# Rescheduling the per-unit side work of the CIN tower: z2 moved into the shared ecols PSUM bank, h1 split in two, tile preparation and the high-part lead moved

A Trainium2 kernel in raw Bass, reviewed for correctness before it was run.

## The reference

~~~python
import numpy as np
import jax
import jax.numpy as jnp
def _softmax(x, axis=-1):
    return jax.nn.softmax(x, axis=axis)
def _gelu(x):
    return jax.nn.gelu(x, approximate=True)
def _silu(x):
    return jax.nn.silu(x)
def _sigmoid(x):
    return jax.nn.sigmoid(x)
def _layernorm(x, axis=-1, eps=1e-05):
    m = jnp.mean(x, axis=axis, keepdims=True)
    v = jnp.var(x, axis=axis, keepdims=True)
    return (x - m) / jnp.sqrt(v + eps)
def _scatter_add(tgt, idx, src, axis=0):
    return tgt.at[idx].add(src)
def _segment_sum(src, seg, n):
    return jax.ops.segment_sum(src, seg, n)
kernel_name = 'mk_dlrm_tower_d1_rec_r8_594f99'
def setup_inputs(seed: int=0):
    np.random.seed(seed)
    _w = jnp.asarray
    def _rec_inputs():
        import jax
        import jax.numpy as jnp
        _tk = jax.random.key(seed)
        dense_ctx = jax.random.normal(jax.random.fold_in(_tk, 190), (1024, 16), jnp.float32)
        ids = jnp.stack([jax.random.randint(jax.random.fold_in(_tk, 200 + f), (1024,), 0, v, jnp.int32) for f, v in enumerate([125000, 125000, 1000, 1250, 125000, 1250, 12500, 1000, 125000, 12500, 125000, 1250, 1250, 125000, 1000, 12500, 1000, 12500, 12500, 1000, 1000, 125000, 12500, 125000, 12500, 125000, 1000, 125000, 1250, 12500, 12500, 1000, 1000, 12500, 1250, 125000, 1250, 12500, 1250])], axis=1)
        tbl_0 = 0.05 * jax.random.normal(jax.random.fold_in(_tk, 500 + 0), (125000, 16), jnp.float32)
        tbl_1 = 0.05 * jax.random.normal(jax.random.fold_in(_tk, 500 + 1), (125000, 16), jnp.float32)
        tbl_2 = 0.05 * jax.random.normal(jax.random.fold_in(_tk, 500 + 2), (1000, 16), jnp.float32)
        tbl_3 = 0.05 * jax.random.normal(jax.random.fold_in(_tk, 500 + 3), (1250, 16), jnp.float32)
        tbl_4 = 0.05 * jax.random.normal(jax.random.fold_in(_tk, 500 + 4), (125000, 16), jnp.float32)
        tbl_5 = 0.05 * jax.random.normal(jax.random.fold_in(_tk, 500 + 5), (1250, 16), jnp.float32)
        tbl_6 = 0.05 * jax.random.normal(jax.random.fold_in(_tk, 500 + 6), (12500, 16), jnp.float32)
        tbl_7 = 0.05 * jax.random.normal(jax.random.fold_in(_tk, 500 + 7), (1000, 16), jnp.float32)
        tbl_8 = 0.05 * jax.random.normal(jax.random.fold_in(_tk, 500 + 8), (125000, 16), jnp.float32)
        tbl_9 = 0.05 * jax.random.normal(jax.random.fold_in(_tk, 500 + 9), (12500, 16), jnp.float32)
        tbl_10 = 0.05 * jax.random.normal(jax.random.fold_in(_tk, 500 + 10), (125000, 16), jnp.float32)
        tbl_11 = 0.05 * jax.random.normal(jax.random.fold_in(_tk, 500 + 11), (1250, 16), jnp.float32)
        tbl_12 = 0.05 * jax.random.normal(jax.random.fold_in(_tk, 500 + 12), (1250, 16), jnp.float32)
        tbl_13 = 0.05 * jax.random.normal(jax.random.fold_in(_tk, 500 + 13), (125000, 16), jnp.float32)
        tbl_14 = 0.05 * jax.random.normal(jax.random.fold_in(_tk, 500 + 14), (1000, 16), jnp.float32)
        tbl_15 = 0.05 * jax.random.normal(jax.random.fold_in(_tk, 500 + 15), (12500, 16), jnp.float32)
        tbl_16 = 0.05 * jax.random.normal(jax.random.fold_in(_tk, 500 + 16), (1000, 16), jnp.float32)
        tbl_17 = 0.05 * jax.random.normal(jax.random.fold_in(_tk, 500 + 17), (12500, 16), jnp.float32)
        tbl_18 = 0.05 * jax.random.normal(jax.random.fold_in(_tk, 500 + 18), (12500, 16), jnp.float32)
        tbl_19 = 0.05 * jax.random.normal(jax.random.fold_in(_tk, 500 + 19), (1000, 16), jnp.float32)
        tbl_20 = 0.05 * jax.random.normal(jax.random.fold_in(_tk, 500 + 20), (1000, 16), jnp.float32)
        tbl_21 = 0.05 * jax.random.normal(jax.random.fold_in(_tk, 500 + 21), (125000, 16), jnp.float32)
        tbl_22 = 0.05 * jax.random.normal(jax.random.fold_in(_tk, 500 + 22), (12500, 16), jnp.float32)
        tbl_23 = 0.05 * jax.random.normal(jax.random.fold_in(_tk, 500 + 23), (125000, 16), jnp.float32)
        tbl_24 = 0.05 * jax.random.normal(jax.random.fold_in(_tk, 500 + 24), (12500, 16), jnp.float32)
        tbl_25 = 0.05 * jax.random.normal(jax.random.fold_in(_tk, 500 + 25), (125000, 16), jnp.float32)
        tbl_26 = 0.05 * jax.random.normal(jax.random.fold_in(_tk, 500 + 26), (1000, 16), jnp.float32)
        tbl_27 = 0.05 * jax.random.normal(jax.random.fold_in(_tk, 500 + 27), (125000, 16), jnp.float32)
        tbl_28 = 0.05 * jax.random.normal(jax.random.fold_in(_tk, 500 + 28), (1250, 16), jnp.float32)
        tbl_29 = 0.05 * jax.random.normal(jax.random.fold_in(_tk, 500 + 29), (12500, 16), jnp.float32)
        tbl_30 = 0.05 * jax.random.normal(jax.random.fold_in(_tk, 500 + 30), (12500, 16), jnp.float32)
        tbl_31 = 0.05 * jax.random.normal(jax.random.fold_in(_tk, 500 + 31), (1000, 16), jnp.float32)
        tbl_32 = 0.05 * jax.random.normal(jax.random.fold_in(_tk, 500 + 32), (1000, 16), jnp.float32)
        tbl_33 = 0.05 * jax.random.normal(jax.random.fold_in(_tk, 500 + 33), (12500, 16), jnp.float32)
        tbl_34 = 0.05 * jax.random.normal(jax.random.fold_in(_tk, 500 + 34), (1250, 16), jnp.float32)
        tbl_35 = 0.05 * jax.random.normal(jax.random.fold_in(_tk, 500 + 35), (125000, 16), jnp.float32)
        tbl_36 = 0.05 * jax.random.normal(jax.random.fold_in(_tk, 500 + 36), (1250, 16), jnp.float32)
        tbl_37 = 0.05 * jax.random.normal(jax.random.fold_in(_tk, 500 + 37), (12500, 16), jnp.float32)
        tbl_38 = 0.05 * jax.random.normal(jax.random.fold_in(_tk, 500 + 38), (1250, 16), jnp.float32)
        _rk = jax.random.fold_in(_tk, 7)
        W_top1 = 0.0606339 * jax.random.normal(jax.random.fold_in(_tk, 801), (272, 512), jnp.float32)
        W_top2 = 0.0441942 * jax.random.normal(jax.random.fold_in(_tk, 802), (512, 256), jnp.float32)
        W_top3 = 0.0625 * jax.random.normal(jax.random.fold_in(_tk, 803), (256, 1), jnp.float32)
        b_top1 = jnp.zeros((512,), jnp.float32)
        b_top2 = jnp.zeros((256,), jnp.float32)
        return (dense_ctx, ids, tbl_0, tbl_1, tbl_2, tbl_3, tbl_4, tbl_5, tbl_6, tbl_7, tbl_8, tbl_9, tbl_10, tbl_11, tbl_12, tbl_13, tbl_14, tbl_15, tbl_16, tbl_17, tbl_18, tbl_19, tbl_20, tbl_21, tbl_22, tbl_23, tbl_24, tbl_25, tbl_26, tbl_27, tbl_28, tbl_29, tbl_30, tbl_31, tbl_32, tbl_33, tbl_34, tbl_35, tbl_36, tbl_37, tbl_38, W_top1, b_top1, W_top2, b_top2, W_top3)
    dense_ctx, ids, tbl_0, tbl_1, tbl_2, tbl_3, tbl_4, tbl_5, tbl_6, tbl_7, tbl_8, tbl_9, tbl_10, tbl_11, tbl_12, tbl_13, tbl_14, tbl_15, tbl_16, tbl_17, tbl_18, tbl_19, tbl_20, tbl_21, tbl_22, tbl_23, tbl_24, tbl_25, tbl_26, tbl_27, tbl_28, tbl_29, tbl_30, tbl_31, tbl_32, tbl_33, tbl_34, tbl_35, tbl_36, tbl_37, tbl_38, W_top1, b_top1, W_top2, b_top2, W_top3 = _rec_inputs()
    def _L0_rec_setup():
        import jax, jax.numpy as jnp
        import numpy as np
        NUM_FIELD = 39
        CIN_SIZE = [128, 128]
        EMBED_DIM = 16
        BATCH = 256
        key = jax.random.key(seed)
        k1, k2, k3 = jax.random.split(key, 3)
        x_emb = jax.random.normal(k1, (BATCH, NUM_FIELD, EMBED_DIM), dtype=jnp.float32)
        W0 = jax.random.normal(k2, (CIN_SIZE[0], NUM_FIELD * NUM_FIELD), dtype=jnp.float32) * 0.02
        W1 = jax.random.normal(k3, (CIN_SIZE[1], CIN_SIZE[0] * NUM_FIELD), dtype=jnp.float32) * 0.02
        return {'x_emb': x_emb, 'W0': W0, 'W1': W1}
    _L0_rec_all = _L0_rec_setup()
    _L0_rec_in = {k: v for k, v in _L0_rec_all.items() if k in ('W0', 'W1')}
    del _L0_rec_all
    return {'dense_ctx': dense_ctx, 'ids': ids, 'tbl_0': tbl_0, 'tbl_1': tbl_1, 'tbl_2': tbl_2, 'tbl_3': tbl_3, 'tbl_4': tbl_4, 'tbl_5': tbl_5, 'tbl_6': tbl_6, 'tbl_7': tbl_7, 'tbl_8': tbl_8, 'tbl_9': tbl_9, 'tbl_10': tbl_10, 'tbl_11': tbl_11, 'tbl_12': tbl_12, 'tbl_13': tbl_13, 'tbl_14': tbl_14, 'tbl_15': tbl_15, 'tbl_16': tbl_16, 'tbl_17': tbl_17, 'tbl_18': tbl_18, 'tbl_19': tbl_19, 'tbl_20': tbl_20, 'tbl_21': tbl_21, 'tbl_22': tbl_22, 'tbl_23': tbl_23, 'tbl_24': tbl_24, 'tbl_25': tbl_25, 'tbl_26': tbl_26, 'tbl_27': tbl_27, 'tbl_28': tbl_28, 'tbl_29': tbl_29, 'tbl_30': tbl_30, 'tbl_31': tbl_31, 'tbl_32': tbl_32, 'tbl_33': tbl_33, 'tbl_34': tbl_34, 'tbl_35': tbl_35, 'tbl_36': tbl_36, 'tbl_37': tbl_37, 'tbl_38': tbl_38, 'W_top1': W_top1, 'b_top1': b_top1, 'W_top2': W_top2, 'b_top2': b_top2, 'W_top3': W_top3, 'L0_rec_W0': _L0_rec_in['W0'], 'L0_rec_W1': _L0_rec_in['W1']}
def reference(dense_ctx, ids, tbl_0, tbl_1, tbl_2, tbl_3, tbl_4, tbl_5, tbl_6, tbl_7, tbl_8, tbl_9, tbl_10, tbl_11, tbl_12, tbl_13, tbl_14, tbl_15, tbl_16, tbl_17, tbl_18, tbl_19, tbl_20, tbl_21, tbl_22, tbl_23, tbl_24, tbl_25, tbl_26, tbl_27, tbl_28, tbl_29, tbl_30, tbl_31, tbl_32, tbl_33, tbl_34, tbl_35, tbl_36, tbl_37, tbl_38, W_top1, b_top1, W_top2, b_top2, W_top3, L0_rec_W0, L0_rec_W1):
    import jax
    import jax.numpy as jnp
    def _L0_rec_ref(x_emb, W0, W1):
        import jax, jax.numpy as jnp
        import numpy as np
        NUM_FIELD = 39
        CIN_SIZE = [128, 128]
        EMBED_DIM = 16
        BATCH = 256
        B, F, D = x_emb.shape
        x = x_emb
        outs = []
        for W in (W0, W1):
            last = x.shape[1]
            inter = (x[:, :, None, :] * x_emb[:, None, :, :]).reshape(B, last * F, D)
            x = jnp.einsum('bid,hi->bhd', inter, W)
            outs.append(x.sum(axis=-1))
        return jnp.concatenate(outs, axis=-1)
    e = jnp.stack([tbl_0[ids[:, 0]], tbl_1[ids[:, 1]], tbl_2[ids[:, 2]], tbl_3[ids[:, 3]], tbl_4[ids[:, 4]], tbl_5[ids[:, 5]], tbl_6[ids[:, 6]], tbl_7[ids[:, 7]], tbl_8[ids[:, 8]], tbl_9[ids[:, 9]], tbl_10[ids[:, 10]], tbl_11[ids[:, 11]], tbl_12[ids[:, 12]], tbl_13[ids[:, 13]], tbl_14[ids[:, 14]], tbl_15[ids[:, 15]], tbl_16[ids[:, 16]], tbl_17[ids[:, 17]], tbl_18[ids[:, 18]], tbl_19[ids[:, 19]], tbl_20[ids[:, 20]], tbl_21[ids[:, 21]], tbl_22[ids[:, 22]], tbl_23[ids[:, 23]], tbl_24[ids[:, 24]], tbl_25[ids[:, 25]], tbl_26[ids[:, 26]], tbl_27[ids[:, 27]], tbl_28[ids[:, 28]], tbl_29[ids[:, 29]], tbl_30[ids[:, 30]], tbl_31[ids[:, 31]], tbl_32[ids[:, 32]], tbl_33[ids[:, 33]], tbl_34[ids[:, 34]], tbl_35[ids[:, 35]], tbl_36[ids[:, 36]], tbl_37[ids[:, 37]], tbl_38[ids[:, 38]]], axis=1)
    z = _L0_rec_ref(e, L0_rec_W0, L0_rec_W1)
    z = z.reshape(z.shape[0], -1)
    h = jnp.concatenate([z, dense_ctx], axis=1)
    h = jnp.maximum(h @ W_top1 + b_top1, 0.0)
    h = jnp.maximum(h @ W_top2 + b_top2, 0.0)
    y = h @ W_top3
    return y
_drawn_inputs = setup_inputs
def setup_inputs(seed=0):
    import zlib
    import numpy as np
    out = dict(_drawn_inputs(seed))
    spreads = {'b_top1': (0.0, 0.1), 'b_top2': (0.0, 0.1)}
    factors = {'tbl_0': 8.0,
     'tbl_1': 8.0,
     'tbl_2': 8.0,
     'tbl_3': 8.0,
     'tbl_4': 8.0,
     'tbl_5': 8.0,
     'tbl_6': 8.0,
     'tbl_7': 8.0,
     'tbl_8': 8.0,
     'tbl_9': 8.0,
     'tbl_10': 8.0,
     'tbl_11': 8.0,
     'tbl_12': 8.0,
     'tbl_13': 8.0,
     'tbl_14': 8.0,
     'tbl_15': 8.0,
     'tbl_16': 8.0,
     'tbl_17': 8.0,
     'tbl_18': 8.0,
     'tbl_19': 8.0,
     'tbl_20': 8.0,
     'tbl_21': 8.0,
     'tbl_22': 8.0,
     'tbl_23': 8.0,
     'tbl_24': 8.0,
     'tbl_25': 8.0,
     'tbl_26': 8.0,
     'tbl_27': 8.0,
     'tbl_28': 8.0,
     'tbl_29': 8.0,
     'tbl_30': 8.0,
     'tbl_31': 8.0,
     'tbl_32': 8.0,
     'tbl_33': 8.0,
     'tbl_34': 8.0,
     'tbl_35': 8.0,
     'tbl_36': 8.0,
     'tbl_37': 8.0,
     'tbl_38': 8.0,
     'L0_rec_W1': 8.0}
    for name, (base, spread) in spreads.items():
        noise = np.random.default_rng([zlib.crc32(name.encode()), seed]).standard_normal(out[name].shape)
        drawn = base * np.exp(spread * noise) if base else spread * noise
        out[name] = jnp.asarray(drawn.astype(out[name].dtype))
    for name, factor in factors.items():
        out[name] = (out[name] * factor).astype(out[name].dtype)
    return out
~~~

## The kernel before

This version passed the check below.

~~~python
from contextlib import ExitStack
import concourse.bass as bass
import numpy as np
from concourse import mybir
F32 = mybir.dt.float32
F32R = mybir.dt.float32r
BF16 = mybir.dt.bfloat16
I32 = mybir.dt.int32
ALU = mybir.AluOpType
ACT = mybir.ActivationFunctionType
B, FIELDS, D, H = 1024, 39, 16, 128
HID1, HID2 = 512, 256
P = 128
BANK = 512
TILES = B // P
COLS = P * D
SHIFTS = 3
CH = SHIFTS * FIELDS
NCH = -(-(FIELDS // 2 + 1) // SHIFTS)
UNITS = 2 * NCH
HALF = COLS // 2
GRP = P // D
QUARTERS = COLS // BANK
GROUPS = BANK // P
FE = FIELDS + 1
A_AT, E_AT = 0, CH
DT = BANK * 2 // P
KT1, MT1 = 3, HID1 // P
MT2 = HID2 // P
NS, NB, NP, NX = 3, 4, 4, 2
HIGH_LEAD = 3
OWN_LAG = 3
def beside_units():
    work = [("x1t0", 0, 2 * BANK)]
    for q in range(QUARTERS):
        if q + 1 < QUARTERS:
            work += [("ecols", q + 1, P), (f"x1t{q + 1}", 0, 2 * BANK)]
        for g in range(GROUPS):
            if q == QUARTERS - 1 and g < 2:
                work.append((f"turn{g}", 0, DT * P))
            work.append((f"g{q * GROUPS + g}", 0, 4 * GRP * FE))
    work += [(f"a{q}", 0, BANK) for q in range(QUARTERS)]
    work += [("z2", f, 4 * P) for f in range(FIELDS)]
    work += [("h1", m, 4 * KT1 * P) for m in range(MT1)] + [("h2", m, 4 * MT1 * P) for m in range(MT2)]
    work += [("y", 0, 4 * MT2 * P)]
    total, at, units = sum(w for *_, w in work), 0, [[] for _ in range(UNITS)]
    for piece, n, w in work:
        units[(at + w // 2) * UNITS // total].append((piece, n))
        at += w
    return units
BESIDE = beside_units()
LAST_PIECE = {"z2": FIELDS - 1, "h1": MT1 - 1, "h2": MT2 - 1}
PREPARE = ("turn0", "turn1", "a0", "a1", "a2", "a3")
def unit_of(piece, n=0):
    return next(u for u in range(UNITS) if (piece, n) in BESIDE[u])
ECOLS0_AT = UNITS - 5
SPLIT_AT = unit_of("turn0") - 2
def scalar_uses(previous, following):
    pieces = dict.fromkeys(piece for unit in BESIDE for piece, _ in unit if piece != "ecols")
    return [x for x in pieces if (following if x in PREPARE else previous)]
FULL, FINAL = scalar_uses(True, True), scalar_uses(True, False)
assert len(PREPARE) % NS == 0 and len(FULL) % NS == 0 and len(FINAL) % NS == 0
class Step:
    def __init__(self, i, t, kind="full"):
        self.i, self.t = i, t
        self.layer0 = kind != "tail"
        self.previous = kind != "first"
        self.following = kind in ("first", "full")
        self.order = scalar_uses(self.previous, self.following)
        self.before = (len(PREPARE) if kind == "first" else
                       2 * len(PREPARE) + (TILES - 2) * len(FULL) + len(FINAL) if kind == "tail" else
                       i * (2 * len(FULL)) + (2 * len(PREPARE) + (t - 1) * len(FULL)))
    def tile(self, scale, plus):
        return self.i * (2 * scale) + (self.t * scale + plus)
    def count_before(self, use):
        order = FULL if self.layer0 else FINAL
        return self.before + (order.index(use) + 1 - len(order))
    def count(self, use):
        return self.before + (self.order.index(use) + 1)
def slot(s, u, tiles_on=0):
    return ((s.t + tiles_on) * UNITS + u) % NP
class Opening(Step):
    def __init__(self):
        super().__init__(0, -1, "first")
        self.before = 0
def steps(eng, opening, step):
    opening(Opening())
    step(Step(0, 0, "first"))
    with eng.Fori(0, TILES // 2 - 1) as j:
        step(Step(j, 1))
        step(Step(j + 1, 0))
    step(Step(TILES // 2 - 1, 1, "final"))
    step(Step(TILES // 2, 0, "tail"))
def cin_tower(nc, ids, tables, dense_t, w0_ij, w0_ji, w1_t, w_top1, w_top2, w_top3, b_top1, b_top2,
              pick, ident_bf, ident_f, own_rows, out):
    with ExitStack() as ctx:
        def sb(name, shape, dt=F32):
            return ctx.enter_context(nc.sbuf_tensor(name, shape, dt))
        def psum(name, shape):
            return ctx.enter_context(nc.psum_tensor(name, shape, F32))
        def sem(name):
            return ctx.enter_context(nc.semaphore(name))
        pick_sb = sb("pick_sb", [CH, CH + FE], BF16)
        idb = sb("idb", [P, P], BF16)
        idf = sb("idf", [P, P])
        own = sb("own", [P, GRP])
        w0h = sb("w0h", [CH, NCH, H], F32R)
        w0l = sb("w0l", [CH, NCH, H], F32R)
        w1_sb = sb("w1_sb", [H, FIELDS, H])
        wt1 = sb("wt1", [P, KT1, HID1])
        wt2 = sb("wt2", [P, MT1, HID2])
        wt3 = sb("wt3", [P, MT2, P])
        bt1 = sb("bt1", [P, MT1])
        bt2 = sb("bt2", [P, MT2])
        dense_sb = sb("dense_sb", [P, B])
        idx = [sb(f"idx{t}", [P, FIELDS], I32) for t in range(2)]
        emb = [sb(f"emb{t}", [P, FIELDS, D]) for t in range(2)]
        rest = sb("rest", [P, FIELDS, D])
        parts = sb("parts", [P, D, 3, FIELDS], BF16)
        emb_t = [sb(f"emb_t{t}", [CH, P, D], BF16) for t in range(2)]
        opa = [sb(f"opa{t}", [CH, COLS]) for t in range(2)]
        opb = [sb(f"opb{n}", [CH, HALF]) for n in range(NB)]
        prod = [sb(f"prod{n}", [CH, HALF]) for n in range(NP)]
        prod_h = [sb(f"prod_h{n}", [CH, HALF], F32R) for n in range(NP)]
        prod_l = [sb(f"prod_l{n}", [CH, HALF], F32R) for n in range(NP)]
        x1 = sb("x1", [H, COLS])
        x1t = [sb(f"x1t{n}", [P, GROUPS, H]) for n in range(2)]
        ediag = [sb(f"ediag{n}", [P, GROUPS, GRP, FE]) for n in range(2)]
        g_sb = sb("g_sb", [H, FE, P])
        z2 = sb("z2", [H, P])
        h1 = sb("h1", [P, MT1, P])
        h2 = sb("h2", [P, MT2, P])
        y = sb("y", [1, B])
        w0_raw = [prod[n][:, 0:NCH * H].rearrange("p (c h) -> p c h", c=NCH) for n in range(2)]
        w0s = x1[0:CH, 0:NCH * H].rearrange("p (c h) -> p c h", c=NCH)
        x1_ps = psum("x1_ps", [P, COLS])
        s_ps = [psum(f"s_ps{n}", [P, BANK]) for n in range(NS)]
        ecol_ps = psum("ecol_ps", [P, BANK])
        loads = sem("loads")
        pads_ready = sem("pads_ready")
        w0_sum = sem("w0_sum")
        w0_high = sem("w0_high")
        w0_ready = sem("w0_ready")
        idx_ready = [sem(f"idx_ready{t}") for t in range(2)]
        tile_begun = sem("tile_begun")
        gathered = [sem(f"gathered{t}") for t in range(2)]
        part0_ready = sem("part0_ready")
        rest_ready = sem("rest_ready")
        part1_ready = sem("part1_ready")
        part2_ready = sem("part2_ready")
        s_full = sem("s_full")
        s_drained = sem("s_drained")
        a_ready = sem("a_ready")
        b_ready = [sem(f"b_ready{n}") for n in range(NB)]
        multiplied = sem("multiplied")
        high_ready = sem("high_ready")
        low_ready = sem("low_ready")
        unit_done = sem("unit_done")
        x1_ready = sem("x1_ready")
        ecol_full = sem("ecol_full")
        ediag_ready = sem("ediag_ready")
        y_stored = sem("y_stored")
        LOADS = [(pick_sb[:, :], pick.bitcast(BF16)), (idb[:, :], ident_bf.bitcast(BF16)),
                 (w0_raw[0], w0_ij), (w0_raw[1], w0_ji),
                 (idf[:, :], ident_f), (own[:, :], own_rows), (w1_sb[:, :, :], w1_t),
                 (wt2[:, :, :], w_top2.rearrange("(k p) n -> p k n", p=P)),
                 (wt3[:, :, :], w_top3.rearrange("(k p) n -> p k n", p=P)),
                 (bt1[:, :], b_top1), (bt2[:, :], b_top2),
                 (wt1[:, 0:2, :], w_top1[0:2 * P].rearrange("(k p) n -> p k n", p=P)),
                 (wt1[0:D, 2, :], w_top1[2 * P:2 * P + D]), (dense_sb[0:D, :], dense_t)]
        PADDED = 2
        block = ctx.enter_context(nc.Block())
        @block.sync
        def _(sp):
            def opening(_):
                for n, (dst, src) in enumerate(LOADS):
                    if n == len(LOADS) - PADDED:
                        sp.wait_ge(pads_ready, 2)
                    sp.dma_start(dst, src).then_inc(loads, 16)
            def step(s):
                if not s.layer0:
                    return
                for u in range(UNITS):
                    c, half = divmod(u, 2)
                    slot = (s.t * UNITS + u) % NB
                    cols = slice(half * HALF, (half + 1) * HALF)
                    if u == 0:
                        sp.wait_ge(a_ready, s.tile(1, 1))
                    sp.wait_ge(multiplied, s.tile(UNITS, u + 1))
                    for k in range(SHIFTS):
                        shift = SHIFTS * c + k
                        sp.dma_start(opb[slot][k * FIELDS:(k + 1) * FIELDS, :],
                                     opa[s.t][shift:shift + FIELDS, cols]).then_inc(b_ready[slot], 16)
            steps(sp, opening, step)
            tail = Step(TILES // 2, 0, "tail")
            sp.wait_ge(s_drained, tail.count("y") + NS)
            sp.dma_start(out, y[:, :]).then_inc(y_stored, 16)
            sp.wait_ge(y_stored, 16)
        @block.gpsimd
        def _(pool):
            nc.gpsimd.dma_start(idx[0][:, :], ids[0]).then_inc(idx_ready[0], 16)
            with pool.Fori(0, TILES // 2) as j:
                for t in range(2):
                    pool.wait_ge(idx_ready[t], j * 16 + 16)
                    pool.wait_ge(rest_ready, j * 2 + (t + 1))
                    pool.sem_inc(tile_begun, 1)
                    for f in range(FIELDS):
                        nc.gpsimd.indirect_dma_start(emb[t][:, f, :], None, tables[f],
                                                     bass.IndirectOffsetOnAxis(idx[t][:, f:f + 1], 0)
                                                     ).then_inc(gathered[t], 16)
                        if f == FIELDS // 2:
                            pool.wait_ge(rest_ready, j * 2 + (t + 2))
                            pool.sem_inc(tile_begun, 1)
                            nc.gpsimd.dma_start(idx[1 - t][:, :], ids[bass.ds(j * 2 + (t + 1), 1)].rearrange(
                                "a p f -> (a p) f")).then_inc(idx_ready[1 - t], 16)
            pool.wait_ge(idx_ready[0], (TILES // 2 + 1) * 16)
        @block.tensor
        def _(pe):
            def ring(s, use):
                pe.wait_ge(s_drained, s.count(use))
                return s_ps[s.order.index(use) % NS]
            def await_drained(s, use):
                pe.wait_ge(s_drained, s.count(use) + NS)
            def turn(s, half):
                bank = ring(s, f"turn{half}")[:, :].bitcast(BF16)
                if half == 0:
                    for part in (part0_ready, part1_ready, part2_ready):
                        pe.wait_ge(part, s.tile(1, 2))
                for d in range(DT):
                    mm = nc.tensor.transpose(bank[0:CH, d * P:(d + 1) * P],
                                             parts[:, half * DT + d, :, :].rearrange("p a f -> p (a f)"), idb[:, :])
                mm.then_inc(s_full, 1)
            def quarter(t, q):
                return emb_t[t][:, :, :].rearrange("p b d -> p (b d)")[:, q * BANK:(q + 1) * BANK]
            def operand_a(s, q):
                if q == 0:
                    await_drained(s, "turn1")
                nc.tensor.matmul(ring(s, f"a{q}")[0:CH, :], pick_sb[:, A_AT:A_AT + CH], quarter(1 - s.t if s.t >= 0 else 0, q),
                                 start=True, stop=True).then_inc(s_full, 1)
            def unit(s, u):
                c, half = divmod(u, 2)
                pe.wait_ge(low_ready, s.tile(UNITS, u + 1))
                if c == 0:
                    pe.wait_ge(x1_ready, s.tile(NX, half + 1))
                n = slot(s, u)
                passes = ((w0h, prod_h[n]), (w0h, prod_l[n]), (w0l, prod_h[n]))
                for k, (w, x) in enumerate(passes):
                    for q in range(2):
                        mm = nc.tensor.matmul(x1_ps[:, half * HALF + q * BANK:half * HALF + (q + 1) * BANK],
                                              w[:, c, :], x[:, q * BANK:(q + 1) * BANK],
                                              start=(c == 0 and k == 0),
                                              stop=(c == NCH - 1 and k == len(passes) - 1))
                mm.then_inc(unit_done, 1)
            def ecols(s, q):
                t = s.t if q == 0 else 1 - s.t
                pe.wait_ge(ediag_ready, s.tile(QUARTERS, (q or QUARTERS) - QUARTERS + 1))
                for g in range(GROUPS):
                    mm = nc.tensor.matmul(ecol_ps[:, g * FE:(g + 1) * FE], quarter(t, q)[:, g * P:(g + 1) * P],
                                          pick_sb[:, E_AT:E_AT + FE], start=True, stop=True)
                mm.then_inc(ecol_full, 1)
            def x1_turn(s, q):
                pe.wait_ge(x1_ready, s.tile(NX, q // 2 + 1))
                bank = ring(s, f"x1t{q}")
                for g in range(GROUPS):
                    at = (q * GROUPS + g) * P
                    mm = nc.tensor.transpose(bank[:, g * P:(g + 1) * P], x1[:, at:at + P], idf[:, :])
                mm.then_inc(s_full, 1)
            def interact(s, n):
                q, g = divmod(n, GROUPS)
                if g == 0:
                    await_drained(s, f"x1t{q}")
                    pe.wait_ge(ediag_ready, s.tile(QUARTERS, q - QUARTERS + 2))
                nc.tensor.matmul(ring(s, f"g{n}")[:, 0:GRP * FE], x1t[q % 2][:, g, :],
                                 ediag[q % 2][:, g, :, :].rearrange("p b f -> p (b f)"),
                                 start=True, stop=True).then_inc(s_full, 1)
            def layer1(s, f):
                if f == 0:
                    await_drained(s, f"g{QUARTERS * GROUPS - 1}")
                    ring(s, "z2")
                mm = nc.tensor.matmul(s_ps[s.order.index("z2") % NS][:, 0:P], w1_sb[:, f, :], g_sb[:, f, :],
                                      start=(f == 0), stop=(f == FIELDS - 1))
                if f == FIELDS - 1:
                    mm.then_inc(s_full, 1)
            def dense_layer(s, use, needs, w, rows, m, outs):
                if m == 0:
                    await_drained(s, needs)
                    ring(s, use)
                for k, x in enumerate(rows):
                    mm = nc.tensor.matmul(s_ps[s.order.index(use) % NS][:, m * P:(m + 1) * P],
                                          w[:, k, m * P:(m + 1) * P], x,
                                          start=(k == 0), stop=(k == len(rows) - 1))
                if m == outs - 1:
                    mm.then_inc(s_full, 1)
            def beside(s, u):
                for piece, n in BESIDE[u]:
                    if not (s.following if piece in PREPARE else s.previous):
                        continue
                    if piece == "ecols":
                        ecols(s, n)
                    elif piece == "z2":
                        layer1(s, n)
                    elif piece == "h1":
                        dense_layer(s, "h1", "z2", wt1, (g_sb[:, FIELDS, :], z2[:, :],
                                                         dense_sb[:, bass.ds(s.tile(P, -P), P)]), n, MT1)
                    elif piece == "h2":
                        dense_layer(s, "h2", "h1", wt2, [h1[:, k, :] for k in range(MT1)], n, MT2)
                    elif piece == "y":
                        dense_layer(s, "y", "h2", wt3, [h2[:, k, :] for k in range(MT2)], n, 1)
                    elif piece.startswith("x1t"):
                        x1_turn(s, int(piece[3:]))
                    elif piece.startswith("turn"):
                        turn(s, int(piece[4:]))
                    elif piece.startswith("a"):
                        operand_a(s, int(piece[1:]))
                    elif piece.startswith("g"):
                        interact(s, int(piece[1:]))
            def opening(s):
                pe.sem_inc(unit_done, NP)
                pe.wait_ge(loads, 16 * len(LOADS))
                turn(s, 0)
                turn(s, 1)
                for q in range(QUARTERS):
                    operand_a(s, q)
                pe.wait_ge(w0_ready, 1)
            def step(s):
                for u in range(UNITS):
                    if s.layer0:
                        unit(s, u)
                    beside(s, u)
                    if s.layer0 and u == ECOLS0_AT:
                        ecols(s, 0)
            steps(pe, opening, step)
        @block.scalar
        def _(act):
            def full(s, use):
                act.wait_ge(s_full, s.count(use))
                return s_ps[s.order.index(use) % NS]
            def split(s, n):
                t = 1 - s.t if s.t >= 0 else 0
                if n == 0:
                    whole = s.i + s.t if s.t >= 0 else 0
                    act.wait_ge(gathered[t], whole * (16 * FIELDS) + 16 * FIELDS)
                else:
                    act.wait_ge(rest_ready, s.tile(1, 2 + 2))
                nc.scalar.copy(parts[:, :, n, :], (emb[t] if n == 0 else rest)[:, :, :].rearrange("p f d -> p d f")
                               ).then_inc((part0_ready, part1_ready)[n], 1)
            def turned(s, half):
                t = 1 - s.t if s.t >= 0 else 0
                bank = full(s, f"turn{half}")
                nc.scalar.copy(emb_t[t][:, :, half * DT:(half + 1) * DT].rearrange("p b d -> p d b"),
                               bank[:, :].bitcast(BF16)[0:CH, :].rearrange("p (d b) -> p d b", d=DT)
                               ).then_inc(s_drained, 1)
            def operand_a(s, q):
                t = 1 - s.t if s.t >= 0 else 0
                nc.scalar.copy(opa[t][:, q * BANK:(q + 1) * BANK], full(s, f"a{q}")[0:CH, :]).then_inc(s_drained, 1)
                if q == QUARTERS - 1:
                    act.drain().then_inc(a_ready, 1)
            def high(s, u, tiles_on=0):
                act.wait_ge(multiplied, s.tile(UNITS, tiles_on * UNITS + u + 1 + NB))
                act.wait_ge(unit_done, s.tile(UNITS, tiles_on * UNITS + u + 1))
                n = slot(s, u, tiles_on)
                nc.scalar.copy(prod_h[n][:, :], prod[n][:, :]).then_inc(high_ready, 1)
            def x1_out(s, half):
                act.wait_ge(unit_done, s.tile(UNITS, UNITS - 1 + half + NP))
                cols = slice(half * HALF, (half + 1) * HALF)
                nc.scalar.copy(x1[:, cols], x1_ps[:, cols]).then_inc(x1_ready, 1)
            def g_out(s, n):
                nc.scalar.copy(g_sb[:, :, n * GRP:(n + 1) * GRP].rearrange("p f b -> p b f"),
                               full(s, f"g{n}")[:, 0:GRP * FE].rearrange("p (b f) -> p b f", b=GRP)
                               ).then_inc(s_drained, 1)
            def relu(s, use, dst, bias, outs):
                bank = full(s, use)
                for m in range(outs):
                    a = nc.scalar.activation(dst[:, m, :], bank[:, m * P:(m + 1) * P], ACT.Relu, bias=bias[:, m:m + 1])
                a.then_inc(s_drained, 1)
            def beside(s, u):
                for use in s.order:
                    if unit_of(use, LAST_PIECE.get(use, 0)) != u:
                        continue
                    if use.startswith("x1t"):
                        q = int(use[3:])
                        nc.scalar.copy(x1t[q % 2][:, :, :].rearrange("p g h -> p (g h)"), full(s, use)[:, :]
                                       ).then_inc(s_drained, 1)
                    elif use.startswith("g"):
                        g_out(s, int(use[1:]))
                    elif use.startswith("turn"):
                        turned(s, int(use[4:]))
                    elif use.startswith("a"):
                        operand_a(s, int(use[1:]))
                    elif use == "z2":
                        nc.scalar.copy(z2[:, :], full(s, use)[:, 0:P]).then_inc(s_drained, 1)
                    elif use == "h1":
                        relu(s, use, h1, bt1, MT1)
                    elif use == "h2":
                        relu(s, use, h2, bt2, MT2)
                    elif use == "y":
                        nc.scalar.copy(y[:, bass.ds(s.tile(P, -P), P)], full(s, use)[0:1, 0:P]).then_inc(s_drained, 1)
            def opening(s):
                act.sem_inc(s_drained, NS)
                act.sem_inc(x1_ready, NX)
                split(s, 0)
                split(s, 1)
                act.wait_ge(w0_sum, 1)
                nc.scalar.copy(w0h[:, :, :], w0s).then_inc(w0_high, 1)
                for half in range(2):
                    turned(s, half)
                for q in range(QUARTERS):
                    operand_a(s, q)
                for u in range(HIGH_LEAD):
                    high(s, u, 1)
            def step(s):
                for u in range(UNITS):
                    if s.layer0 and u + HIGH_LEAD < UNITS:
                        high(s, u + HIGH_LEAD)
                    elif s.layer0 and s.following:
                        high(s, u + HIGH_LEAD - UNITS, 1)
                    if s.following and u == SPLIT_AT:
                        split(s, 0)
                    if s.following and u == SPLIT_AT + 1:
                        split(s, 1)
                    beside(s, u)
                    if s.layer0 and u >= UNITS - 2:
                        x1_out(s, u - (UNITS - 2))
            steps(act, opening, step)
        @block.vector
        def _(dve):
            def split(s, n):
                if n == 0:
                    t = 1 - s.t if s.t >= 0 else 0
                    dve.wait_ge(part0_ready, s.tile(1, 2))
                    nc.vector.tensor_tensor(rest[:, :, :], emb[t][:, :, :],
                                            parts[:, :, 0, :].rearrange("p d f -> p f d"),
                                            ALU.subtract).then_inc(rest_ready, 1)
                else:
                    dve.wait_ge(part1_ready, s.tile(1, 2))
                    nc.vector.tensor_tensor(parts[:, :, 2, :], rest[:, :, :].rearrange("p f d -> p d f"),
                                            parts[:, :, 1, :], ALU.subtract).then_inc(part2_ready, 1)
            def multiply(s, u):
                half, n = u % 2, s.t * UNITS + u
                if s.previous or u >= NP:
                    dve.wait_ge(low_ready, s.tile(UNITS, u + 1 - NP))
                dve.wait_ge(b_ready[n % NB], s.i * (2 * UNITS // NB * 16 * SHIFTS) + (n // NB + 1) * 16 * SHIFTS)
                nc.vector.tensor_tensor(prod[n % NP][:, :], opa[s.t][:, half * HALF:(half + 1) * HALF],
                                        opb[n % NB][:, :], ALU.mult).then_inc(multiplied, 1)
            def low(s, u, tiles_on=0):
                at = tiles_on * UNITS + u
                dve.wait_ge(unit_done, s.tile(UNITS, at + 1))
                dve.wait_ge(high_ready, s.tile(UNITS, at + 1))
                n = slot(s, u, tiles_on)
                nc.vector.tensor_tensor(prod_l[n][:, :], prod[n][:, :], prod_h[n][:, :].bitcast(F32),
                                        ALU.subtract).then_inc(low_ready, 1)
            def own_blocks(s, q):
                dve.wait_ge(s_drained, (s.count(f"x1t{q}") if q >= 2 else
                                        s.count_before(f"g{QUARTERS * GROUPS - 1}")) + NS)
                dve.wait_ge(ecol_full, s.tile(QUARTERS, q - QUARTERS + 1))
                shape = [P, GROUPS, GRP, FIELDS]
                cols = ecol_ps[:, 0:GROUPS * FE].rearrange("p (g f) -> p g f", g=GROUPS)[:, :, 0:FIELDS]
                nc.vector.tensor_tensor(ediag[q % 2][:, :, :, 0:FIELDS], cols.unsqueeze(2).to_broadcast(shape),
                                        own[:, :].unsqueeze(1).unsqueeze(3).to_broadcast(shape),
                                        ALU.mult).then_inc(ediag_ready, 1)
            def opening(s):
                dve.sem_inc(multiplied, NB)
                dve.sem_inc(rest_ready, 2)
                dve.sem_inc(ediag_ready, 1)
                nc.vector.memset(wt1[:, KT1 - 1, :], 0.0).then_inc(pads_ready, 1)
                nc.vector.memset(dense_sb[:, :], 0.0).then_inc(pads_ready, 1)
                dve.wait_ge(loads, 16 * len(LOADS))
                nc.vector.tensor_tensor(w0s, w0_raw[0], w0_raw[1], ALU.add).then_inc(w0_sum, 1)
                for n in range(2):
                    nc.vector.tensor_copy(ediag[n][:, :, :, FIELDS],
                                          own[:, :].unsqueeze(1).to_broadcast([P, GROUPS, GRP]))
                split(s, 0)
                split(s, 1)
                dve.wait_ge(w0_high, 1)
                nc.vector.tensor_tensor(w0l[:, :, :], w0s, w0h[:, :, :].bitcast(F32),
                                        ALU.subtract).then_inc(w0_ready, 1)
            def step(s):
                for u in range(UNITS):
                    if s.layer0:
                        multiply(s, u)
                    if u:
                        if s.layer0:
                            low(s, u - 1)
                    elif s.previous:
                        low(s, UNITS - 1, -1)
                    for q in range(QUARTERS):
                        if s.previous and u == (unit_of("ecols", q) + OWN_LAG if q else 0):
                            own_blocks(s, q)
                    if s.following and u == SPLIT_AT + HIGH_LEAD:
                        split(s, 0)
                    if s.following and u == SPLIT_AT + HIGH_LEAD + 1:
                        split(s, 1)
            steps(dve, opening, step)
def _constants():
    one = 0x3F80
    part_field = np.arange(CH) % FIELDS
    wanted = [np.arange(CH) % FIELDS, np.arange(FE)]
    pick = np.where(part_field[:, None] == np.concatenate(wanted)[None, :], one, 0).astype(np.uint16)
    own_rows = (np.arange(P)[:, None] // D == np.arange(GRP)[None, :]).astype(np.float32)
    return {"pick": pick, "ident_bf": np.where(np.eye(P) == 1, one, 0).astype(np.uint16),
            "ident_f": np.eye(P, dtype=np.float32), "own_rows": own_rows}
def _pair_weights(w0):
    w = w0.reshape(H, FIELDS, FIELDS)
    ij = np.zeros((CH, NCH, H), w0.dtype)
    ji = np.zeros((CH, NCH, H), w0.dtype)
    i = np.arange(FIELDS)
    for t in range(NCH):
        for k in range(SHIFTS):
            s = SHIFTS * t + k
            rows = slice(k * FIELDS, (k + 1) * FIELDS)
            j = (i + s) % FIELDS
            ij[rows, t] = w[:, i, j].T
            if 0 < s < FIELDS // 2:
                ji[rows, t] = w[:, j, i].T
    return ij, ji
def kernel(**inputs):
    import concourse.bacc as bacc
    from concourse.bass_utils import run_bass_kernel_spmd
    a = {k: np.ascontiguousarray(v) for k, v in inputs.items()}
    arrays = {"ids": np.pad(a["ids"], ((0, P), (0, 0))).reshape(TILES + 1, P, FIELDS)}
    arrays |= {f"tbl_{f}": a[f"tbl_{f}"] for f in range(FIELDS)}
    arrays["dense_t"] = np.ascontiguousarray(a["dense_ctx"].T)
    arrays["w0_ij"], arrays["w0_ji"] = _pair_weights(a["L0_rec_W0"])
    arrays["w1_t"] = np.ascontiguousarray(a["L0_rec_W1"].reshape(H, H, FIELDS).transpose(1, 2, 0))
    arrays |= {"w_top1": a["W_top1"], "w_top2": a["W_top2"], "w_top3": np.pad(a["W_top3"], ((0, 0), (0, P - 1))),
               "b_top1": np.ascontiguousarray(a["b_top1"].reshape(MT1, P).T),
               "b_top2": np.ascontiguousarray(a["b_top2"].reshape(MT2, P).T)}
    arrays |= _constants()
    nc = bacc.Bacc("TRN2", target_bir_lowering=False, num_devices=1)
    ap = {k: nc.dram_tensor(k, v.shape, mybir.dt.from_np(v.dtype), kind="ExternalInput").ap()
          for k, v in arrays.items()}
    out = nc.dram_tensor("score", (1, B), F32, kind="ExternalOutput").ap()
    tables = [ap.pop(f"tbl_{f}") for f in range(FIELDS)]
    cin_tower(nc, tables=tables, out=out, **ap)
    r = run_bass_kernel_spmd(nc, [arrays], core_ids=[0])
    return r.results[0]["score"].reshape(B, 1)
~~~

## The change

The change evens out the TensorE side work that runs between the layer-0 units and keeps the pairs in `AFTER_A_UNIT` at least a unit apart. The long z2 accumulation leaves the three-bank ring for the bank that ecols uses, with its own pair of semaphores, so the next tile's transposes and operand matmuls can be placed inside it. The h1 layer becomes two ring uses of two output blocks each. The first step gets its own placement for the preparation, the splits start three units before the transposes, and ScalarE rounds the high part two units ahead instead of three.

~~~diff
--- before.py
+++ after.py
@@ -27,37 +27,42 @@
 DT = BANK * 2 // P
 KT1, MT1 = 3, HID1 // P
 MT2 = HID2 // P
 NS, NB, NP, NX = 3, 4, 4, 2
-HIGH_LEAD = 3
+HIGH_LEAD = 2
 OWN_LAG = 3
+TURN_AFTER, A_AFTER = 8, 20
+AFTER_A_UNIT = {"g0": "x1t0", "h1a": "z2", "h2": "h1b", "y": "h2"}
 def beside_units():
     work = [("x1t0", 0, 2 * BANK)]
     for q in range(QUARTERS):
         if q + 1 < QUARTERS:
             work += [("ecols", q + 1, P), (f"x1t{q + 1}", 0, 2 * BANK)]
-        for g in range(GROUPS):
-            if q == QUARTERS - 1 and g < 2:
-                work.append((f"turn{g}", 0, DT * P))
-            work.append((f"g{q * GROUPS + g}", 0, 4 * GRP * FE))
-    work += [(f"a{q}", 0, BANK) for q in range(QUARTERS)]
-    work += [("z2", f, 4 * P) for f in range(FIELDS)]
-    work += [("h1", m, 4 * KT1 * P) for m in range(MT1)] + [("h2", m, 4 * MT1 * P) for m in range(MT2)]
-    work += [("y", 0, 4 * MT2 * P)]
-    total, at, units = sum(w for *_, w in work), 0, [[] for _ in range(UNITS)]
+        work += [(f"g{q * GROUPS + g}", 0, 4 * GRP * FE) for g in range(GROUPS)]
+    for f in range(FIELDS):
+        work.append(("z2", f, 4 * P))
+        if f == TURN_AFTER:
+            work += [(f"turn{n}", 0, DT * P) for n in range(2)]
+        if f == A_AFTER:
+            work += [(f"a{q}", 0, BANK) for q in range(QUARTERS)]
+    work += [("ecols", 0, P)]
+    work += [(h, m, 4 * KT1 * P) for h in ("h1a", "h1b") for m in range(MT1 // 2)]
+    work += [("h2", m, 4 * MT1 * P) for m in range(MT2)] + [("y", 0, 4 * MT2 * P)]
+    total, at, u, least, units = sum(w for *_, w in work), 0, 0, {}, [[] for _ in range(UNITS)]
     for piece, n, w in work:
-        units[(at + w // 2) * UNITS // total].append((piece, n))
+        u = max(u, (at + w // 2) * (UNITS - 1) // total, least.get(AFTER_A_UNIT.get(piece), -1) + 1)
+        units[u].append((piece, n))
+        least[piece] = u
         at += w
     return units
 BESIDE = beside_units()
-LAST_PIECE = {"z2": FIELDS - 1, "h1": MT1 - 1, "h2": MT2 - 1}
+FIRST_TURN, FIRST_A = 9, 10
+LAST_PIECE = {"h1a": MT1 // 2 - 1, "h1b": MT1 // 2 - 1, "h2": MT2 - 1}
 PREPARE = ("turn0", "turn1", "a0", "a1", "a2", "a3")
 def unit_of(piece, n=0):
     return next(u for u in range(UNITS) if (piece, n) in BESIDE[u])
-ECOLS0_AT = UNITS - 5
-SPLIT_AT = unit_of("turn0") - 2
 def scalar_uses(previous, following):
-    pieces = dict.fromkeys(piece for unit in BESIDE for piece, _ in unit if piece != "ecols")
+    pieces = dict.fromkeys(piece for unit in BESIDE for piece, _ in unit if piece not in ("ecols", "z2"))
     return [x for x in pieces if (following if x in PREPARE else previous)]
 FULL, FINAL = scalar_uses(True, True), scalar_uses(True, False)
 assert len(PREPARE) % NS == 0 and len(FULL) % NS == 0 and len(FINAL) % NS == 0
 class Step:
@@ -71,8 +76,16 @@
                        2 * len(PREPARE) + (TILES - 2) * len(FULL) + len(FINAL) if kind == "tail" else
                        i * (2 * len(FULL)) + (2 * len(PREPARE) + (t - 1) * len(FULL)))
     def tile(self, scale, plus):
         return self.i * (2 * scale) + (self.t * scale + plus)
+    def beside(self, u):
+        if not self.previous:
+            return ([("turn0", 0), ("turn1", 0)] * (u == FIRST_TURN) + [(f"a{q}", 0) for q in range(QUARTERS)] *
+                    (u == FIRST_A) + [("ecols", 0)] * (u == unit_of("ecols")))
+        return [(piece, n) for piece, n in BESIDE[u]
+                if (self.following if piece in PREPARE else self.layer0 if (piece, n) == ("ecols", 0) else True)]
+    def split_at(self):
+        return (unit_of("turn0") if self.previous else FIRST_TURN) - 3
     def count_before(self, use):
         order = FULL if self.layer0 else FINAL
         return self.before + (order.index(use) + 1 - len(order))
     def count(self, use):
@@ -134,9 +147,9 @@
         w0_raw = [prod[n][:, 0:NCH * H].rearrange("p (c h) -> p c h", c=NCH) for n in range(2)]
         w0s = x1[0:CH, 0:NCH * H].rearrange("p (c h) -> p c h", c=NCH)
         x1_ps = psum("x1_ps", [P, COLS])
         s_ps = [psum(f"s_ps{n}", [P, BANK]) for n in range(NS)]
-        ecol_ps = psum("ecol_ps", [P, BANK])
+        misc_ps = psum("misc_ps", [P, BANK])
         loads = sem("loads")
         pads_ready = sem("pads_ready")
         w0_sum = sem("w0_sum")
         w0_high = sem("w0_high")
@@ -158,8 +171,10 @@
         unit_done = sem("unit_done")
         x1_ready = sem("x1_ready")
         ecol_full = sem("ecol_full")
         ediag_ready = sem("ediag_ready")
+        z2_full = sem("z2_full")
+        z2_ready = sem("z2_ready")
         y_stored = sem("y_stored")
         LOADS = [(pick_sb[:, :], pick.bitcast(BF16)), (idb[:, :], ident_bf.bitcast(BF16)),
                  (w0_raw[0], w0_ij), (w0_raw[1], w0_ji),
                  (idf[:, :], ident_f), (own[:, :], own_rows), (w1_sb[:, :, :], w1_t),
@@ -253,10 +268,12 @@
                 mm.then_inc(unit_done, 1)
             def ecols(s, q):
                 t = s.t if q == 0 else 1 - s.t
                 pe.wait_ge(ediag_ready, s.tile(QUARTERS, (q or QUARTERS) - QUARTERS + 1))
+                if q == 0 and s.previous:
+                    pe.wait_ge(z2_ready, s.tile(1, 0))
                 for g in range(GROUPS):
-                    mm = nc.tensor.matmul(ecol_ps[:, g * FE:(g + 1) * FE], quarter(t, q)[:, g * P:(g + 1) * P],
+                    mm = nc.tensor.matmul(misc_ps[:, g * FE:(g + 1) * FE], quarter(t, q)[:, g * P:(g + 1) * P],
                                           pick_sb[:, E_AT:E_AT + FE], start=True, stop=True)
                 mm.then_inc(ecol_full, 1)
             def x1_turn(s, q):
                 pe.wait_ge(x1_ready, s.tile(NX, q // 2 + 1))
@@ -275,38 +292,41 @@
                                  start=True, stop=True).then_inc(s_full, 1)
             def layer1(s, f):
                 if f == 0:
                     await_drained(s, f"g{QUARTERS * GROUPS - 1}")
-                    ring(s, "z2")
-                mm = nc.tensor.matmul(s_ps[s.order.index("z2") % NS][:, 0:P], w1_sb[:, f, :], g_sb[:, f, :],
+                    pe.wait_ge(ediag_ready, s.tile(QUARTERS, 1))
+                mm = nc.tensor.matmul(misc_ps[:, 0:P], w1_sb[:, f, :], g_sb[:, f, :],
                                       start=(f == 0), stop=(f == FIELDS - 1))
                 if f == FIELDS - 1:
-                    mm.then_inc(s_full, 1)
-            def dense_layer(s, use, needs, w, rows, m, outs):
+                    mm.then_inc(z2_full, 1)
+            def dense_layer(s, use, w, rows, m, outs, first=0):
                 if m == 0:
-                    await_drained(s, needs)
                     ring(s, use)
+                at = (first + m) * P
                 for k, x in enumerate(rows):
-                    mm = nc.tensor.matmul(s_ps[s.order.index(use) % NS][:, m * P:(m + 1) * P],
-                                          w[:, k, m * P:(m + 1) * P], x,
+                    mm = nc.tensor.matmul(s_ps[s.order.index(use) % NS][:, m * P:(m + 1) * P], w[:, k, at:at + P], x,
                                           start=(k == 0), stop=(k == len(rows) - 1))
                 if m == outs - 1:
                     mm.then_inc(s_full, 1)
             def beside(s, u):
-                for piece, n in BESIDE[u]:
-                    if not (s.following if piece in PREPARE else s.previous):
-                        continue
+                for piece, n in s.beside(u):
                     if piece == "ecols":
                         ecols(s, n)
                     elif piece == "z2":
                         layer1(s, n)
-                    elif piece == "h1":
-                        dense_layer(s, "h1", "z2", wt1, (g_sb[:, FIELDS, :], z2[:, :],
-                                                         dense_sb[:, bass.ds(s.tile(P, -P), P)]), n, MT1)
+                    elif piece in ("h1a", "h1b"):
+                        if (piece, n) == ("h1a", 0):
+                            pe.wait_ge(z2_ready, s.tile(1, 0))
+                        dense_layer(s, piece, wt1, (g_sb[:, FIELDS, :], z2[:, :],
+                                                    dense_sb[:, bass.ds(s.tile(P, -P), P)]), n, MT1 // 2,
+                                    MT1 // 2 * (piece == "h1b"))
                     elif piece == "h2":
-                        dense_layer(s, "h2", "h1", wt2, [h1[:, k, :] for k in range(MT1)], n, MT2)
+                        if n == 0:
+                            await_drained(s, "h1b")
+                        dense_layer(s, "h2", wt2, [h1[:, k, :] for k in range(MT1)], n, MT2)
                     elif piece == "y":
-                        dense_layer(s, "y", "h2", wt3, [h2[:, k, :] for k in range(MT2)], n, 1)
+                        await_drained(s, "h2")
+                        dense_layer(s, "y", wt3, [h2[:, k, :] for k in range(MT2)], n, 1)
                     elif piece.startswith("x1t"):
                         x1_turn(s, int(piece[3:]))
                     elif piece.startswith("turn"):
                         turn(s, int(piece[4:]))
@@ -326,10 +346,8 @@
                 for u in range(UNITS):
                     if s.layer0:
                         unit(s, u)
                     beside(s, u)
-                    if s.layer0 and u == ECOLS0_AT:
-                        ecols(s, 0)
             steps(pe, opening, step)
         @block.scalar
         def _(act):
             def full(s, use):
@@ -367,16 +385,20 @@
             def g_out(s, n):
                 nc.scalar.copy(g_sb[:, :, n * GRP:(n + 1) * GRP].rearrange("p f b -> p b f"),
                                full(s, f"g{n}")[:, 0:GRP * FE].rearrange("p (b f) -> p b f", b=GRP)
                                ).then_inc(s_drained, 1)
-            def relu(s, use, dst, bias, outs):
+            def relu(s, use, dst, bias, outs, first=0):
                 bank = full(s, use)
                 for m in range(outs):
-                    a = nc.scalar.activation(dst[:, m, :], bank[:, m * P:(m + 1) * P], ACT.Relu, bias=bias[:, m:m + 1])
+                    a = nc.scalar.activation(dst[:, first + m, :], bank[:, m * P:(m + 1) * P], ACT.Relu,
+                                             bias=bias[:, first + m:first + m + 1])
                 a.then_inc(s_drained, 1)
             def beside(s, u):
-                for use in s.order:
-                    if unit_of(use, LAST_PIECE.get(use, 0)) != u:
+                for use, n in s.beside(u):
+                    if use == "z2" and n == FIELDS - 1:
+                        act.wait_ge(z2_full, s.tile(1, 0))
+                        nc.scalar.copy(z2[:, :], misc_ps[:, 0:P]).then_inc(z2_ready, 1)
+                    if use not in s.order or n != LAST_PIECE.get(use, 0):
                         continue
                     if use.startswith("x1t"):
                         q = int(use[3:])
                         nc.scalar.copy(x1t[q % 2][:, :, :].rearrange("p g h -> p (g h)"), full(s, use)[:, :]
@@ -386,12 +408,12 @@
                     elif use.startswith("turn"):
                         turned(s, int(use[4:]))
                     elif use.startswith("a"):
                         operand_a(s, int(use[1:]))
-                    elif use == "z2":
-                        nc.scalar.copy(z2[:, :], full(s, use)[:, 0:P]).then_inc(s_drained, 1)
-                    elif use == "h1":
-                        relu(s, use, h1, bt1, MT1)
+                    elif use == "h1a":
+                        relu(s, use, h1, bt1, MT1 // 2)
+                    elif use == "h1b":
+                        relu(s, use, h1, bt1, MT1 // 2, MT1 // 2)
                     elif use == "h2":
                         relu(s, use, h2, bt2, MT2)
                     elif use == "y":
                         nc.scalar.copy(y[:, bass.ds(s.tile(P, -P), P)], full(s, use)[0:1, 0:P]).then_inc(s_drained, 1)
@@ -413,11 +435,11 @@
                     if s.layer0 and u + HIGH_LEAD < UNITS:
                         high(s, u + HIGH_LEAD)
                     elif s.layer0 and s.following:
                         high(s, u + HIGH_LEAD - UNITS, 1)
-                    if s.following and u == SPLIT_AT:
+                    if s.following and u == s.split_at():
                         split(s, 0)
-                    if s.following and u == SPLIT_AT + 1:
+                    if s.following and u == s.split_at() + 1:
                         split(s, 1)
                     beside(s, u)
                     if s.layer0 and u >= UNITS - 2:
                         x1_out(s, u - (UNITS - 2))
@@ -453,9 +475,9 @@
                 dve.wait_ge(s_drained, (s.count(f"x1t{q}") if q >= 2 else
                                         s.count_before(f"g{QUARTERS * GROUPS - 1}")) + NS)
                 dve.wait_ge(ecol_full, s.tile(QUARTERS, q - QUARTERS + 1))
                 shape = [P, GROUPS, GRP, FIELDS]
-                cols = ecol_ps[:, 0:GROUPS * FE].rearrange("p (g f) -> p g f", g=GROUPS)[:, :, 0:FIELDS]
+                cols = misc_ps[:, 0:GROUPS * FE].rearrange("p (g f) -> p g f", g=GROUPS)[:, :, 0:FIELDS]
                 nc.vector.tensor_tensor(ediag[q % 2][:, :, :, 0:FIELDS], cols.unsqueeze(2).to_broadcast(shape),
                                         own[:, :].unsqueeze(1).unsqueeze(3).to_broadcast(shape),
                                         ALU.mult).then_inc(ediag_ready, 1)
             def opening(s):
@@ -485,11 +507,11 @@
                         low(s, UNITS - 1, -1)
                     for q in range(QUARTERS):
                         if s.previous and u == (unit_of("ecols", q) + OWN_LAG if q else 0):
                             own_blocks(s, q)
-                    if s.following and u == SPLIT_AT + HIGH_LEAD:
+                    if s.following and u == s.split_at() + HIGH_LEAD:
                         split(s, 0)
-                    if s.following and u == SPLIT_AT + HIGH_LEAD + 1:
+                    if s.following and u == s.split_at() + HIGH_LEAD + 1:
                         split(s, 1)
             steps(dve, opening, step)
 def _constants():
     one = 0x3F80
~~~

## The check

The check is the build for the chip, then a run in the instruction-level simulator with its race detector on. The run must end, and the outputs must be finite and agree with the reference within bounds. The ways it can end:

A. it passes
B. a data race: two accesses to the same memory (SBUF, PSUM or DRAM) that nothing orders, a PSUM bank conflict among them
C. a semaphore race: a wait that different increments can meet, or an increment or clear that is not ordered with a wait and can change what the wait sees
D. deadlock or hang: instructions wait on each other for ever, whether the build finds the cycle, the simulator stops, or the run times out
E. NaN or inf turns up in an output or on the way
F. wrong values: finite, but they differ from the reference by more than the check allows
G. a read of memory that was never written or still holds another tile's data, or an access out of bounds
H. the build refuses the kernel: no space, an operand or instruction that the hardware rules do not allow, or a check of the builder such as low-precision accumulation
I. the chip stops the program with an error

## The review, before the run

**Schedule.** The work totals 60416 over 13 slots.
- Units 0–4: {x1t0, ecols1, x1t1}; {g0–g3, ecols2, x1t2, g4}; {g5–g7, ecols3}; {x1t3, g8–g10}; {g11–g14}.
- Units 5–10: {g15, z2 0–5}; {z2 6–8, turn0/1, z2 9–10}; {z2 11–19}; {z2 20, a0–a3, z2 21–24}; {z2 25–33}; {z2 34–38, ecols0}.
- Units 11–13: {h1a, h1b}; {h2}; {y}. The last index is 13, in range.

**Ring counts.** FULL has 30 uses, FINAL 24 and PREPARE 6, all multiples of 3, so banks stay aligned across steps. TensorE and ScalarE walk the same `s.beside(u)` list, so drain order equals `s.order`. h1a and h1b increment `s_full` once each, at m=1, matching `LAST_PIECE`. Total drains are 12+180+24+24=240, and sync waits for 240+NS.

**misc_ps.**
- z2 f=0 waits `ediag_ready` ≥ 4T+1, which is own_blocks(3) of step T (initial 1, four per step).
- ScalarE reads the bank after `z2_full` ≥ T.
- ecols0 waits `z2_ready` ≥ T before overwriting. Both semaphores rise once per step from T=1.
- own_blocks(0) of the next step waits `ecol_full`, so DVE follows ScalarE.
- No other group starts in this bank while z2 is open: ecols1–3 end in unit 2 and ecols0 follows f=38. Turn and a use other banks, so the zero-region rule on the Trainium skill's PSUM page is respected.
- Step 0 skips the `z2_ready` wait and has no z2. The tail skips ecols0. `ecol_full` reaches 29 after step 7, as the tail needs.

**Buffers reused.**
- z2 in SBUF: `z2_full` of step T follows the h1 reads of T−1 in TensorE order.
- g_sb: ScalarE has waited for h1b before the next g0.
- x1t[0] and ediag[0]: x1t2 follows g3. x1t[1] and ediag[1]: x1t3 follows g7.
- emb_t: turn in unit 6 follows ecols1–3 of the same parity.
- opa: ScalarE has already waited for later `multiplied` counts.
- parts and rest: the chain part0 → rest → part1 → part2 → turn → `s_full` is intact.

**Deadlock, the place of least trust.** With `HIGH_LEAD = 2`, ScalarE iteration u waits for multiply(u+2). A blocking DVE wait at iteration v may therefore need ScalarE side work only up to v−2.
- own_blocks(3) runs at 2+3=5 and needs x1t3 drained in ScalarE iteration 3: exactly at the limit, but legal. ScalarE iteration 3 needs only multiply(5), issued before own_blocks(3).
- own_blocks(2) at 4 needs x1t2 from iteration 1. own_blocks(1) at 3 needs ecols1 from unit 0.
- g4 in unit 1 needs own_blocks(1). DVE iteration 3 needs high(2) from ScalarE iteration 0 and nothing from unit 1.
- Splits: ScalarE at 3 and 4, DVE at 5 and 6; in step 0, 6 and 7 against 8 and 9. DVE iteration 5 finishes split(0) before multiply(6), which ScalarE iteration 4 needs; its split(1) then frees DVE iteration 6.
- ecols0 waits for ScalarE iteration 10, which needs multiply(12) and unit 8. Neither needs unit 11.
- Unit 13 needs low(13), in DVE's next iteration 0. Its multiply(0) needs `a_ready`, raised in ScalarE iteration 8, or 10 in step 0. The tail still runs that low.
- The gather for tile T+1 waits only for splits of tiles up to T.

**High/low slots.** high(u) still waits `unit_done` for unit u−4. Opening rounds 0 and 1, steps do 2–13, then the next tile's 0 and 1: no gap and no duplicate.

**Indices.** h1b uses weight columns, bias and destination at first+m, and bank columns at m. PSUM stays at 4+3+1=8 banks. No removed name is still used. Arithmetic and dtypes are unchanged.

Chances: A 89%, B 3%, C 1%, D 4%, E 0.5%, F 1%, G 0.5%, H 1%, I 0%.

Forecast: A

## The result

The version passed the check.

## An earlier try

An earlier version of this change deadlocked:

~~~text
DeadlockException: Deadlock detected!
simulate(): machine quiescent with 15 timeline(s) still parked — deadlock:
  core 0 I-187: parked on SemWait { wait: SyncWait { sync_type: semaphore, id: 121, ant_name: Some("multiplied"), wait_mode: sem_ge_reg, wait_value: None, wait_reg: Some("SP_tmp_184") }, receive_overhead_ns: 0 }
  core 0 I-2164: parked on SemWait { wait: SyncWait { sync_type: semaphore, id: 114, ant_name: Some("s_full"), wait_mode: sem_ge_reg, wait_value: None, wait_reg: Some("Activation_tmp_2161") }, receive_overhead_ns: 8 }
  core 0 I-2166: parked on DeviceAcquire { device: Engine { engine: Activation, component: WAIT_STAGE }, role: OTHER, parts: DeviceParts { mask: 65535, mode: 0 } }
  core 0 I-2913: parked on SemWait { wait: SyncWait { sync_type: semaphore, id: 126, ant_name: Some("ecol_full"), wait_mode: sem_ge_reg, wait_value: None, wait_reg: Some("DVE_tmp_2910") }, receive_overhead_ns: 7 }
  core 0 I-2915: parked on DeviceAcquire { device: Engine { engine: DVE, component: WAIT_STAGE }, role: OTHER, parts: DeviceParts { mask: 65535, mode: 0 } }
[cut]
~~~

From that version to this one:

~~~diff
--- before.py
+++ after.py
@@ -47,9 +47,9 @@
     work += [("ecols", 0, P)]
     work += [(h, m, 4 * KT1 * P) for h in ("h1a", "h1b") for m in range(MT1 // 2)]
     work += [("h2", m, 4 * MT1 * P) for m in range(MT2)] + [("y", 0, 4 * MT2 * P)]
-    total, at, least, units = sum(w for *_, w in work), 0, {}, [[] for _ in range(UNITS)]
+    total, at, u, least, units = sum(w for *_, w in work), 0, 0, {}, [[] for _ in range(UNITS)]
     for piece, n, w in work:
-        u = max((at + w // 2) * (UNITS - 1) // total, least.get(AFTER_A_UNIT.get(piece), -1) + 1)
+        u = max(u, (at + w // 2) * (UNITS - 1) // total, least.get(AFTER_A_UNIT.get(piece), -1) + 1)
         units[u].append((piece, n))
         least[piece] = u
         at += w
@@ -506,7 +506,7 @@
                     elif s.previous:
                         low(s, UNITS - 1, -1)
                     for q in range(QUARTERS):
-                        if s.previous and u == (unit_of("ecols", q) + OWN_LAG) % UNITS:
+                        if s.previous and u == (unit_of("ecols", q) + OWN_LAG if q else 0):
                             own_blocks(s, q)
                     if s.following and u == s.split_at() + HIGH_LEAD:
                         split(s, 0)
~~~

## Which parts matter

Each of these was run through the same check:

- the change without its part at lines 279 to 308 (from `ring(s, "z2")`) of the kernel before: was refused by the build ("ValueError: 'z2' is not in list /   line 318, in beside: layer1(s, n) /   line 296, in layer1: ring(s, "z2")")

## Why

T is the step number, `2*i + t`. The first step with `s.previous` is trip j=0's `Step(j, 1)`, so T=1.

**Where own_blocks(0) stands decided the earlier try.** In that try it ran at `(unit_of("ecols", q) + OWN_LAG) % UNITS`, which is (10+3)%14 = 13.
- DVE code order in T=1 was then own_blocks(1) at u=3, (2) at 4, (3) at 5 and (0) at 13.
- TensorE order in unit 0 begins x1t0, ecols1, x1t1.
- ecols1 waits for `ediag_ready` ≥ 4·1−2 = 2. The opening gives 1. The second is meant to come from own_blocks(0), but in this order the first increment DVE could give is own_blocks(1)'s.
- own_blocks(1) waits for `ecol_full` ≥ 2. Step 0's ecols0 gives 1, so ecols1 must supply the second.

So own_blocks(1) waits for ecols1, and ecols1 waits for one more own_blocks increment, while own_blocks(0), which was meant to give it, stands behind own_blocks(1) on DVE. The log fits: DVE is parked on `ecol_full` and ScalarE on `s_full` (by the count, x1t1, which stands behind ecols1). TensorE's parked line falls in the cut. Here `unit_of("ecols", q) + OWN_LAG if q else 0` puts own_blocks(0) first, and the chain runs (0), ecols1, (1), ecols2, (2), ecols3, (3).

**Order of the g pieces.** The earlier schedule had no running maximum. g0 was pushed to unit 1 by `"g0": "x1t0"`, while g1 (4096·13//60416 = 0) stayed in unit 0. `interact` calls `await_drained` for x1t0 and waits for `ediag_ready` only when `g == 0`, so g1 would have read `x1t[0]` with no wait for the copy that fills it. The `ediag_ready` value that g0 waits for, 4T−2, is one that ecols1 waits for earlier on TensorE, so that wait was not the one missing. ecols1 stands before g1 on TensorE, so that try stopped first and the race was not run. `u = max(u, ...)` now keeps g0 ahead of g1.

**z2 outside the ring.** z2 is open from unit 5 to unit 10 with turn0, turn1 and a0–a3 between its matmuls. As a ring use it would have index 20 and a0 index 23, the same bank. a0 would wait for z2's drain, which needs f=38 behind a0 on TensorE. By the count that is a deadlock (not run). Splitting h1 keeps FULL at 30 uses, which the `NS` assert needs.

**misc_ps.** ecols0 directly follows f=38 in unit 10 and writes columns 0–159. ScalarE copies columns 0–127 out. `pe.wait_ge(z2_ready, s.tile(1, 0))` is the wait that separates them; without it write and read would be unordered (not run). Before z2, `pe.wait_ge(ediag_ready, s.tile(QUARTERS, 1))` repeats the value 4T+1 that g12 has already waited for on TensorE.

**HIGH_LEAD.** own_blocks(3) at DVE u=5 needs x1t3 drained, which is ScalarE's side work of unit 3. ScalarE does `high(s, u + HIGH_LEAD)` first. With 2, high(5) needs multiply(5), already issued at u=5. With 3 and the same schedule, high(6) would need multiply(6), which stands behind own_blocks(3). By the count that deadlocks (not run).

**What the evidence leaves open.** The two changes from the earlier try, the running maximum and the own_blocks line, were made together. The count assigns the deadlock to the own_blocks line, but no run separates them. The run without lines 279–308 was refused because `ring(s, "z2")` looks up a name that `scalar_uses` now leaves out. It shows only that the two edits belong together, and says nothing about synchronisation. No timing is shown, so a gain in speed is not established.

## On a chip

The Trainium skill's page "PSUM — Partial Sum Buffer" says two engines on one bank and quadrant at once raise an error rather than stall. Here semaphores in the code order the TensorE, ScalarE and DVE accesses to `misc_ps`. No chip run is shown, so behaviour and speed on hardware stay open.

## The review in hindsight

The forecast was right. What decided it was the rule drawn from `HIGH_LEAD = 2`, that a blocking DVE wait at iteration v may need ScalarE side work "only up to v−2", checked against own_blocks(3) "exactly at the limit". The unit table, the ring total of 240 and the `misc_ps` waits also hold up.

One link was not followed. The review wrote "own_blocks(1) at 3 needs ecols1 from unit 0" and stopped there. It did not ask what ecols1 needs, which is own_blocks(0) through `ediag_ready` ≥ 4T−2. By the count, that link is where the earlier try deadlocked. The line `unit_of("ecols", q) + OWN_LAG if q else 0` closes it, though it is unchanged from the kernel before and so stands in the diff only as a context line.

The review also listed g0 ahead of g1 without saying that `max(u, ...)` secures this and that, of g0–g3, only g0 calls `await_drained` for x1t0.

## What to carry to other kernels

When pieces are rescheduled across engines whose semaphores count, follow each wait through the whole chain, and confirm that on every engine the increments stand in the order in which the waits count them. A producer moved to a later slot of the same step can end up behind an instruction that waits, through another engine, for its increment, as own_blocks(0) did in the earlier try. If a placement rule pushes one piece of a group later, check that the pieces relying on that piece's waits move with it.
